# A change to a kernel

A Trainium2 kernel in raw Bass. Each change is traced through the code before it is run; then its result is given, and at the end why.

## The inputs

From the reference program:

~~~python
kernel_name = 'mk_gnn_ffn_d1_gnn_r32_635c2d'
~~~

The reference program's inputs, by name, type and shape:

~~~text
x: float32 [10000, 512]
src: int32 [5000]
dst: int32 [5000]
edge_type_2: int32 [5000]
L0_gnn_basis1: float32 [30, 512, 512]
L0_gnn_att1: float32 [2, 30]
L0_gnn_gate_w1: float32 [2, 512, 1]
L0_gnn_root1: float32 [512, 512]
L0_gnn_bias1: float32 [512]
L0_gnn_basis2: float32 [30, 512, 512]
L0_gnn_att2: float32 [2, 30]
L0_gnn_gate_w2: float32 [2, 512, 1]
L0_gnn_root2: float32 [512, 512]
L0_gnn_bias2: float32 [512]
L0_ffn_gate_w: float32 [8, 512]
L0_ffn_gate_b: float32 [8]
L0_ffn_sw1: float32 [2, 64, 512]
L0_ffn_sb1: float32 [2, 64]
L0_ffn_sw2: float32 [2, 512, 64]
L0_ffn_sb2: float32 [2, 512]
L0_ffn_rw1: float32 [8, 64, 512]
L0_ffn_rb1: float32 [8, 64]
L0_ffn_rw2: float32 [8, 512, 64]
L0_ffn_rb2: float32 [8, 512]
~~~

## The kernel

This version passes the check below. Parts that the changes do not touch are left out, as marked.

~~~python
from contextlib import ExitStack
import concourse.bass as bass
from concourse import mybir
F32 = mybir.dt.float32
F32R = mybir.dt.float32r
I32 = mybir.dt.int32
I16 = mybir.dt.int16
ALU = mybir.AluOpType
ACT = mybir.ActivationFunctionType
AX_X = mybir.AxisListType.X
P = 128
EPS = 1e-5
class Pos:
    def __init__(self, k, i=None, step=0):
        self.k, self.i, self.step = k, i, step
    def __add__(self, n):
        return Pos(self.k + n, self.i, self.step)
    def times(self, a, b=0):
        c = a * self.k + b
        return c if self.i is None else self.i * (a * self.step) + c
    def div(self, n):
        assert self.step % n == 0
        return Pos(self.k // n, self.i, self.step // n)
    def mod(self, n):
        assert self.step % n == 0
        return self.k % n
def wait(eng, sem, value):
    if not isinstance(value, int) or value > 0:
        eng.wait_ge(sem, value)
def gnn_moe_kernel(nc, x, src, dst, etype, basis, att, gate_w, root, bias,
                   moe_gate_wT, moe_gate_b, w1T, sb1, rb1, w2T, sb2, rb2, out):
# ... lines 32 to 37 stand in the diff
    FH = w1T.shape[1]
    FC = FH // P
    NT = N // P + 1
    TAIL = N - P
    NG = NT // 2
    assert N % P and NT == 2 * NG + 1 and NT % 8 == 7
    PW = 2 * P
    NPAIR = (E + R * (PW - 1)) // PW
    ET = 2 * NPAIR
    assert NPAIR % 2 == 1
    ER, EC = 125, E // 125
    ISUB = 120 // NB
    BP = NB * ISUB
# ... lines 51 to 68 stand in the diff
    src_rows = nc.dram_tensor("src_rows", (ET, P), I16, kind="Internal").ap()
    w_dram = [nc.dram_tensor(f"w_dram{l}", (R * ISUB, P, H), F32, kind="Internal").ap() for l in range(2)]
    ctx = ExitStack()
    with ctx:
        base = nc.sbuf_base + (-nc.sbuf_base) % 64
        top = [base]
        def place(name, shape, dt=F32, at=None):
            size = 2 if dt == I16 else 4
            for n in shape[1:]:
                size *= n
            if at is None:
                at = top[0]
                top[0] = at + size + (-size) % 32
            return nc.alloc_sbuf_tensor_at(name, shape, dt, offset=at), at + size + (-size) % 32
        def sb(name, shape, dt=F32):
            return place(name, shape, dt)[0]
# ... lines 85 to 87 left out
        before = sb("before", [P, P])
# ... lines 89 to 126 left out
        zeros = sb("zeros", [P, H])
        gw = sb("gw", [P, KC, NE])
# ... lines 129 to 132 left out
        b2 = sb("b2", [P, H])
        b2lo = sb("b2lo", [P, H])
        b2r = sb("b2r", [P, H], F32R)
        lo_row = sb("lo_row", [P, 1])
# ... lines 137 to 144 stand in the diff
        wevac, a4 = place("wevac", [P, 2, 2, H], at=a3)
        th_b, a5 = place("th_b", [P, 2, H], F32R, at=a3)
        tl_b, a6 = place("tl_b", [P, 2, H], F32R, at=a5)
        assert a6 <= a4 and e3 <= a3 <= e4
        late = max(e4, a4)
        top[0] = late
        root2h, root2l = sb("root2h", [P, KC, H], F32R), sb("root2l", [P, KC, H], F32R)
        root2_end = top[0]
        wrh, wrl = sb("wrh", [P, R * ISUB, H], F32R), sb("wrl", [P, R * ISUB, H], F32R)
        m_at = top[0]
# ... lines 155 to 192 stand in the diff
        qnmr = sb("qnmr", [P, 2, QT])
        lg = sb("lg", [P, QT, NE])
        lg2 = sb("lg2", [P, QT, NE])
# ... lines 196 to 199 left out
        pr = sb("pr", [P, QT, NE])
        mx8 = sb("mx8", [P, QT, 8])
        topv = sb("topv", [P, QT, 8])
        rest = sb("rest", [P, QT, NE])
# ... lines 204 to 210 stand in the diff
        def sem(name):
            return ctx.enter_context(nc.semaphore(name))
# ... lines 213 to 218 left out
        s_zero_rows = sem("trash_rows_zeroed")
        s_chain = sem("vector_chain")
# ... lines 221 to 237 left out
        s_tp = sem("transposed")
        s_hi = sem("hi_written")
        s_lo = sem("lo_written")
        s_mm = sem("product_done")
        s_y = sem("y_written")
# ... lines 243 to 248 stand in the diff
        s_gate = sem("gate_logit")
        s_sig = sem("gate_value")
        s_eh = sem("gated_hi")
        s_el = sem("gated_lo")
        s_scat = [sem(f"scattered{j}") for j in range(2)]
        s_bin = [sem(f"basis_loaded{i}") for i in range(2)]
        s_w = sem("w_rows_formed")
# ... lines 256 to 258 left out
        s_wh = sem("w_hi")
        s_wlo = sem("w_lo")
# ... lines 261 to 273 left out
        s_ewh = sem("expert_weights_hi")
        s_ewl = sem("expert_weights_lo")
        s_sm2 = sem("moe_small_loaded")
        s_qs = sem("moe_small_made")
        s_zin = [sem(f"z_loaded{i}") for i in range(4)]
        s_xr = [sem(f"x_loaded{i}") for i in range(2)]
        s_zx = sem("z_plus_x")
# ... lines 281 to 302 left out
        def wait_apart(eng, sem, value):
            wait(eng, sem, value)
# ... lines 305 to 323 stand in the diff
                self.layer = LAYER[phase]
                self.T = t + START[phase]
                self.n = t + NODES_BEFORE[phase]
                self.g = t.div(2)
                self.gg = t.div(2) + (NG + 1) * self.layer
# ... lines 329 to 337 left out
        def scattered(eng, layer):
            for j in range(2):
                eng.wait_ge(s_scat[j], 16 * NPAIR * (layer + 1))
# ... lines 341 to 352 left out
        def walk(eng, phase, step):
            stop = CS
            for t in range(8):
                step(Step(phase, Pos(t)))
            with eng.Fori(1, stop // 8) as i:
                for k in range(8):
# ... lines 359 to 371 stand in the diff
            pairs = table[0:2 * P * NG, :].rearrange("(g p j) d -> g p j d", p=P, j=2)
            if g.i is None:
# ... lines 374 to 379 stand in the diff
            for q in range(4):
                group(Pos(q))
            with eng.Fori(1, NQ // 4 - 1) as i:
# ... lines 383 to 392 left out
        def _(sp):
            def load_pair(phase, g):
                gg = g + (NG + 1) * LAYER[phase]
                tiles = 1 if g.i is None and g.k == NG else 2
                table = x if phase == SA else y1
                sp.dma_start(xin[:, gg.mod(4), 0:tiles, :], pair_rows(table, g, tiles)).then_inc(s_xin[gg.mod(4)], 16)
            def load_basis(layer, c):
                rows = basis[layer].rearrange("b (s i) o -> (b s) i o", s=ISUB)
                sl = slice(4 * c.k, 4 * c.k + 4) if c.i is None else bass.ds(c.times(4), 4)
                cg = c + CS * layer
                for q in (slice(0, BMAIN), slice(BMAIN, BP)):
                    sp.dma_start(basis_t[q, cg.mod(2), :, :], rows[q, sl, :]).then_inc(s_bin[cg.mod(2)], 16)
            def store_w(layer, u):
                ug = u + CS // 2 * layer
                wait(sp, s_wv, ug.times(2, 2))
                rows = w_dram[layer].rearrange("m (u c j) o -> u j m c o", c=2, j=4)
                for j in range(4):
                    if u.i is None:
                        dst_rows = rows[u.k, j]
                    else:
                        dst_rows = rows[bass.ds(u.times(1), 1), j].rearrange("u m c o -> m (u c) o")
                    sp.dma_start(dst_rows, wevac[32 * j:32 * j + R * ISUB, ug.mod(2), :, :]).then_inc(s_wst[ug.mod(2)], 16)
            def step(st):
                if st.phase == SC and st.t.i is None and st.t.k == 0:
                    scattered(sp, 0)
# ... lines 418 to 423 stand in the diff
                    more = st.t.i is not None or st.g.k + 4 <= NG
                    if st.phase == SC and st.t.i is None and st.g.k + 4 == NA // 2:
                        sp.wait_ge(s_late, 16 * LATE_DMAS)
                    if more:
                        if st.phase == SA:
                            wait(sp, s_norm, st.n.times(1, 2))
                        else:
                            wait(sp, s_tp, st.T.times(1, 2))
                        load_pair(st.phase, st.g + 4)
# ... lines 433 to 445 stand in the diff
                        sp.wait_ge(s_mm, C0)
                    rows = slice(4 * first, 4 * last)
                    sp.dma_start(wrl[rows, :, :].bitcast(F32),
                                 w_dram[st.layer].rearrange("m i o -> i m o")[rows]).then_inc(s_wl, 16)
            def store_pair(phase, g):
                gg = g + (NG + 1) * LAYER[phase]
# ... lines 452 to 468 stand in the diff
                sp.dma_start(t[:], a.rearrange("(p c) -> p c", p=ER)).then_inc(s_edges, 16)
            load_pair(SA, Pos(0))
            sp.dma_start(stage0[:], root[0].rearrange("(k p) o -> p k o", p=P)).then_inc(s_root[0], 16)
            for l in range(2):
                sp.dma_start(bias_b[l][:], bias[l].rearrange("(a d) -> a d", a=1).to_broadcast([P, H])).then_inc(s_small, 16)
                for s in range(R):
                    sp.dma_start(gatew[l][:, s, :], gate_w[l][s].rearrange("d a -> a d").to_broadcast([P, H])).then_inc(s_small, 16)
            for g in range(1, 4):
                load_pair(SA, Pos(g))
            for c in range(2):
                load_basis(0, Pos(c))
# ... lines 480 to 488 stand in the diff
            for c in range(1, FC):
                sp.dma_start(b1[:, c:c + 1], rb1[2 * c - 2:2 * c, :].rearrange("e (f a) -> (e f) a", a=1)).then_inc(s_sm2, 16)
            for i in range(3):
                sp.dma_start(b2[i * NR2:i * NR2 + NE, :], rb2).then_inc(s_sm2, 16)
                sp.dma_start(b2[i * NR2 + NE:(i + 1) * NR2, :], sb2).then_inc(s_sm2, 16)
            walk(sp, SA, step)
# ... lines 495 to 500 stand in the diff
            def q_rows(table, q):
                if q.i is None and q.k == NQ - 1:
                    return table[N - QLAST * P:N, :].rearrange("(p j) d -> p j d", j=QLAST)
# ... lines 504 to 514 left out
            def load_z(q):
                n = q_tiles(q)
                wait(sp, s_ost[q.mod(4)], q.div(4).times(16))
                sp.dma_start(zr[:, q.mod(4), 0:n, :], q_rows(z, q)).then_inc(s_zin[q.mod(4)], 16)
            def load_x(q):
                n = q_tiles(q)
                wait(sp, s_zx, q.times(1, -1))
                sp.dma_start(xr[:, q.mod(2), 0:n, :], q_rows(x, q)).then_inc(s_xr[q.mod(2)], 16)
            def store_group(q):
                n = q_tiles(q)
                wait(sp, s_oe, q.times(QT, n))
# ... lines 526 to 537 stand in the diff
                load_group(q + 3)
            walk_groups(sp, group)
# ... lines 540 to 543 left out
        def _(pool):
# ... lines 545 to 629 left out
            pool.dma_start(row_src[:],
                           src_rows.rearrange("(a t) p -> a (t p)", a=1).to_broadcast([P, ET * P])).then_inc(s_srcb, 16)
            def gather(pr):
                for e, t in ((pr.e, 2 * pr.u), (pr.e + 1, 2 * pr.u + 1)):
                    wait(pool, s_xn, e - 5)
                    pool.indirect_dma_start(out=gx[:, e % 6, :], out_offset=None, in_=x if pr.phase == SB else y1,
                                            in_offset=bass.IndirectOffsetOnAxis(ap=dst_slot[:, t:t + 1], axis=0))\
                        .then_inc(s_gx[e % 6], 16)
            def scatter(pr):
# ... lines 639 to 645 stand in the diff
                    wait(pool, s_scat[j], 16 * pr.U)
                for e, t in ((pr.e, 2 * pr.u), (pr.e + 1, 2 * pr.u + 1)):
                    pool.wait_ge(s_msg, e + 1)
# ... lines 649 to 683 left out
            pool.wait_ge(s_y, NT)
            again = P - N % P
            pool.dma_start(y1[TAIL + again:N, :], xn_e[again:P, 0, :], accum_op=ALU.add).then_inc(s_late, 16)
            pool.wait_ge(s_late, 16 * LATE_DMAS)
            for u in range(3):
                gather(Pair(SD, u))
            for u in range(-4, 0):
# ... lines 691 to 696 stand in the diff
                if not missing(q + 2):
                    group_rstd(q + 2)
# ... lines 699 to 703 left out
            def add_x(q):
                n = tiles_of(q)
                wait(pool, s_zin[q.mod(4)], q.div(4).times(16, 16))
# ... lines 707 to 714 stand in the diff
            walk_groups(pool, group)
        @block.scalar
        def _(act):
            act.wait_ge(s_root[0], 16)
            act.activation(root1h[:], stage0[:], ACT.Copy).then_inc(s_rooth, 1)
            def norm(st):
                par, j = st.gg.mod(4), st.t.mod(2)
                wait(act, s_stat, st.gg.times(1, 1))
                if st.phase == SL and st.t.k < NA + 2:
                    wait(act, s_tp, st.t.k - 1)
                else:
                    wait(act, s_tp, st.T.times(1, -1))
                act.activation(xn_a[:, st.t.mod(2), :], xin[:, par, j, :], ACT.Identity,
                               bias=nmr[:, par, j:j + 1], scale=rstd[:, par, j:j + 1]).then_inc(s_norm, 1)
            def hi(st):
# ... lines 730 to 736 stand in the diff
                    wait(act, s_tp, pr.T + b + 1)
                    wait(act, s_mm, pr.T - 2)
                    act.activation(th[pr.own][:, b, :], tpb[(pr.T + b) % 2][:], ACT.Copy).then_inc(s_hi, 1)
            def edge_xn(pr):
                for e in (pr.e, pr.e + 1):
                    s = e % 4
                    wait(act, s_el, e - 3)
# ... lines 744 to 766 left out
            def w_evac(c):
                u = c.div(2)
                wait(act, s_w, c.times(1, 1))
                if c.mod(2) == 0:
                    wait(act, s_wst[u.mod(2)], u.div(2).times(64))
                act.activation(wevac[:, u.mod(2), c.mod(2), :], wb[c.mod(2)][:], ACT.Copy).then_inc(s_wv, 1)
            def w_hi(layer, m):
                act.wait_ge(s_wl, 32 * (layer + 1))
# ... lines 775 to 786 stand in the diff
                    message(Pair(phase, u - 1), 1)
                if a1:
# ... lines 789 to 791 left out
                if a3:
                    edge_xn(a3)
# ... lines 794 to 802 stand in the diff
                if a1:
                    hi(a1)
                if a2 and st.phase == SA:
# ... lines 806 to 809 left out
                if c is not None:
                    w_evac(c)
                if st.t.i is None:
# ... lines 813 to 821 stand in the diff
            norm(Step(SA, Pos(1)))
            hi(Step(SA, Pos(0)))
            walk(act, SA, step)
# ... lines 825 to 827 left out
            message(Pair(SB, NPAIR - 1), 1)
            for st in late_steps:
                if not is_tail(st):
# ... lines 831 to 842 stand in the diff
                wait(act, s_qtp, q.times(KC))
                for j in range(n):
# ... lines 845 to 882 left out
            def group(q):
# ... lines 884 to 894 left out
                if not missing(q + 2):
                    q_norm(q + 2)
# ... lines 897 to 903 stand in the diff
            q_exp(Pos(0))
# ... lines 905 to 908 left out
        def _(pe):
            def product(out_ap, hi_t, lo_t, hi_m, lo_m, ks, start=True, stop=True):
                ks = list(ks)
                for k in ks:
                    for a, b in ((hi_t, hi_m), (lo_t, hi_m), (hi_t, lo_m)):
                        first = start and k == ks[0] and a is hi_t and b is hi_m
                        last = stop and k == ks[-1] and b is lo_m
                        ins = pe.matmul(out_ap, a(k), b(k), start=first, stop=last)
# ... lines 917 to 921 left out
            def transpose(st):
                s = st.T.mod(2)
                wait(pe, s_lo, st.T.times(1, -1))
                if st.layer == 0:
                    wait(pe, s_norm, st.n.times(1, 1))
                    source = xn_a[:, st.t.mod(2), :]
                else:
                    if st.t.mod(2) == 0:
                        wait(pe, s_xin[st.gg.mod(4)], st.gg.div(4).times(16, 16))
                    source = xin[:, st.gg.mod(4), st.t.mod(2), :]
                for k in range(KC):
                    ins = pe.transpose(tpb[s][:, k * P:(k + 1) * P], source[:, k * P:(k + 1) * P], ident[:])
                ins.then_inc(s_tp, 1)
            def edge_turn(pr):
                wait(pe, s_same, 2 * pr.U + 2)
                wait(pe, s_el, pr.e + 2)
                for b in range(2):
                    wait(pe, s_lo, pr.T + b - 1)
                    for k in (2 * b, 2 * b + 1):
                        o = tpb[(pr.T + b) % 2][:, (k % 2) * PW:(k % 2 + 1) * PW]
                        for j in range(2):
                            m = same[:, pr.U % 2, j, :]
                            pe.matmul(o, eh[:, j, k * P:(k + 1) * P], m, start=j == 0, stop=False)
                            ins = pe.matmul(o, el[:, j, k * P:(k + 1) * P], m, start=False, stop=j == 1)
                    ins.then_inc(s_tp, 1)
            def multiply(st):
                s = st.T.mod(2)
# ... lines 949 to 954 stand in the diff
                product(outb[s][:], lambda k: th_a[:, s, k * P:(k + 1) * P], lambda k: tl_a[:, s, k * P:(k + 1) * P],
                        lambda k: rh[:, k, :], lambda k: rl[:, k, :], range(KC)).then_inc(s_mm, 1)
            def edge_multiply(pr):
                wait(pe, s_lo, pr.T + 2)
                r = pe.value_load(rel[0:1, pr.u:pr.u + 1], min_val=0, max_val=R - 1)
                def w(t):
                    return lambda k: t[:, bass.ds(r * ISUB + k, 1), :].rearrange("p m o -> p (m o)")
                for j in range(2):
# ... lines 963 to 969 stand in the diff
            def w_rows(c, layer):
                wait(pe, s_bin[c.mod(2)], c.div(2).times(32, 32))
                wait(pe, s_wv, c.times(1, -1))
                for j in range(4):
                    ins = pe.matmul(wb[c.mod(2)][32 * j:32 * j + 32, :], att_block[layer][:], basis_t[:, c.mod(2), j, :],
                                    start=True, stop=True, tile_position=(0, 32 * j))
                ins.then_inc(s_w, 1)
# ... lines 977 to 1004 left out
            for st in late_steps:
# ... lines 1006 to 1016 stand in the diff
                n = tiles_of(q)
                if k == 0:
                    wait(pe, s_qn, q.times(QT, n))
                wait(pe, s_qtl, q.times(KC, k - 1))
                if k < 2:
                    wait(pe, s_oe, q.times(QT, k - 1 - QT))
                for j in range(n):
                    ins = pe.transpose(tpb[k % 2][:, j * P:(j + 1) * P], tn[:, j, k * P:(k + 1) * P], ident[:])
# ... lines 1025 to 1097 left out
        def _(dve):
            chained = [0]
            def link(ins):
                chained[0] += 1
                ins.then_inc(s_chain, 1)
                dve.wait_ge(s_chain, chained[0])
# ... lines 1104 to 1131 left out
            for l in range(2):
                link(dve.memset(att_block[l][:], 0.0))
                for r in range(R):
                    ins = dve.tensor_scalar(att_block[l][:, r * ISUB:(r + 1) * ISUB], sub_mask[:], att_c[:, l, r:r + 1],
                                            None, ALU.mult)
                link(ins)
            def pair_stats(st):
                par, j = st.gg.mod(4), st.t.mod(2)
                n = 1 if is_tail(st) else 2
                if j == 0:
                    wait(dve, s_xin[par], st.gg.div(4).times(16, 16))
# ... lines 1143 to 1145 left out
                    for i in range(n):
                        dve.bn_aggr(mv[:, par, i, :], bn[:, par, i, :]).then_inc(s_ag, 1)
# ... lines 1148 to 1154 stand in the diff
                    ins = dve.tensor_tensor(tl_a[:, s, :], tpb[s][:], th_a[:, s, :].bitcast(F32), ALU.subtract)
                ins.then_inc(s_lo, 1)
            def edge_turned_lo(pr):
                for b in range(2):
                    wait(dve, s_hi, pr.T + b + 1)
                    dve.tensor_tensor(tl[pr.own][:, b, :], tpb[(pr.T + b) % 2][:], th[pr.own][:, b, :].bitcast(F32),
# ... lines 1161 to 1174 stand in the diff
                    s = e % 4
                    wait(dve, s_gx[e % 6], 16 * (e // 6 + 1))
                    wait(dve, s_xn, e - 3)
# ... lines 1178 to 1204 left out
            def edge_same(pr):
                if pr.U > 1:
                    dve.wait_ge(s_tp, pr.T - 2 if pr.u > 1 else (pr.u + 1) * 2 + B0 + ET - 4)
                rows = row_src[:, pr.u * PW:(pr.u + 1) * PW]
# ... lines 1209 to 1212 left out
            def w_lo(layer, m):
                dve.wait_ge(s_wh, R * ISUB * layer + m + 1)
                dve.tensor_tensor(wrl[:, m, :], wrl[:, m, :].bitcast(F32), wrh[:, m, :].bitcast(F32),
# ... lines 1216 to 1225 stand in the diff
            def find_repeats(first, count):
                for t in range(first, first + count):
# ... lines 1228 to 1258 left out
            def step(st):
# ... lines 1260 to 1271 left out
                if st.t.i is None:
                    if st.phase == SA and st.t.k == 1:
                        dve.wait_ge(s_rooth, 2)
                        dve.tensor_tensor(root2l[:], stage1[:], root2h[:].bitcast(F32), ALU.subtract).then_inc(s_rootl, 1)
                    if st.phase == SA and st.t.k == TURN_AT + 1:
                        dve.wait_ge(s_turned, 1)
                        dve.tensor_copy(src_row16[:], bank[7][0:ET, 0:P]).then_inc(s_row16, 1)
                    if st.phase == SA and st.t.k == REPEATS_AT:
                        dve.wait_ge(s_srcb, 16)
                    if st.phase == SA and REPEATS_AT <= st.t.k < REPEATS_AT + ET // 3:
# ... lines 1282 to 1290 stand in the diff
                pair_stats(Step(SA, Pos(t)))
            dve.wait_ge(s_rooth, 1)
            dve.tensor_tensor(root1l[:], stage0[:], root1h[:].bitcast(F32), ALU.subtract).then_inc(s_rootl, 1)
# ... lines 1294 to 1300 left out
            for st in late_steps:
                if not is_tail(st):
                    lo(Step(SL, st.t + 1))
                y_out(st)
            lo(Step(SC, Pos(0)))
# ... lines 1306 to 1334 stand in the diff
                    if j == 0:
                        wait(dve, s_zx, q.times(1, 1))
                    dve.bn_stats(qbn[:, s, j, :], zr[:, q.mod(4), j, :]).then_inc(s_qbn, 1)
                if done:
                    n = tiles_of(q)
                    wait_apart(dve, s_qbn, q.times(QT, n))
                    for j in range(n):
                        dve.bn_aggr(qmv[:, s, j, :], qbn[:, s, j, :]).then_inc(s_qag, 1)
# ... lines 1343 to 1365 left out
            ROUTER = 14
# ... lines 1367 to 1403 left out
            def group(q):
# ... lines 1405 to 1416 left out
                chain, _ = steps(nxt, ROUTER)
                if not missing(nxt):
                    route_a(nxt, chain)
                q_out(q, 0)
                if not missing(nxt):
# ... lines 1422 to 1433 stand in the diff
            route_a(Pos(0), chain)
            q_stats(Pos(1), range(QT), True)
# ... lines 1436 to 1465 left out
~~~

## The check

Each version is built for the chip and then run in the instruction-level simulator with its race detector on. The run must end, and the outputs must be finite and agree with the reference within bounds. A version can fail by a data race, a semaphore race, a deadlock, NaN or inf, wrong values, a read of memory that it has not written, or a refusal by the build. The simulator fills memory that was never written with NaN and refuses most reads of bytes that still belong to an earlier tile.

## Change 1, to the kernel above

~~~diff
--- before.py
+++ after.py
@@ -32,6 +32,7 @@
     N, H = x.shape
     E = src.shape[0]
     KC = H // P
+    QT = 4
     NB = basis[0].shape[0]
     R = att[0].shape[0]
     NE = rb1.shape[0]
@@ -51,18 +52,18 @@
     BMAIN = BP // 16 * 16
     CS = P // 4
     EARLY = 28
-    TURN_AT, REPEATS_AT, W_SPLIT_AT = 34, 41, 68
+    TURN_AT, REPEATS_AT, W_SPLIT_AT = 34, 42, [68, 64]
     LEADS = {19: -4, 15: -3, 11: -2, 0: -1}
     TRASH = N
     NQ = N // (4 * P) + 1
-    QT = 4
     QLAST = 3
-    LATE = 5
-    NA = NT - LATE
-    assert NA % 2 == 0 and LATE < 8
-    A0, B0, L0, C0, D0 = 0, NA, NA + ET, NT + ET, 2 * NT + ET
-    SA, SB, SL, SC, SD = "A", "B", "late A", "C", "D"
-    NSTORE = [16 * ((NA // 2 + 1) // 2), 16 * (NA // 4)]
+    LATE, LATE2 = 5, 11
+    NA, NC = NT - LATE, NT - LATE2
+    assert NA % 2 == 0 and LATE < 8 and NC % QT == 0
+    A0, B0, L0, C0 = 0, NA, NA + ET, NT + ET
+    D0, E0 = C0 + NC, C0 + NC + ET
+    SA, SB, SL, SC, SD, SE = "A", "B", "late A", "C", "D", "late C"
+    FORMED = [0, 2]
     y1 = nc.dram_tensor("y1", (N + PW, H), F32, kind="Internal").ap()
     z = nc.dram_tensor("z", (N + PW, H), F32, kind="Internal").ap()
     records = nc.dram_tensor("records", (P * ET, 2), I32, kind="Internal").ap()
@@ -137,8 +138,10 @@
         common = top[0]
         w1h, e1 = place("w1h", [P, KC, FH], F32R, at=common)
         w1l, e2 = place("w1l", [P, KC, FH], F32R, at=e1)
-        w2h, e3 = place("w2h", [P, FC, H], F32R, at=e2)
-        w2l, e4 = place("w2l", [P, FC, H], F32R, at=e3)
+        w2l, e3 = place("w2l", [P, FC, H], F32R, at=e2)
+        w2h, e4 = place("w2h", [P, FC, H], F32R, at=e3)
+        stage_w1, _ = place("stage_w1", [P, KC, FH], at=e1)
+        stage_w2, _ = place("stage_w2", [P, FC, H], at=e2)
         root1h, a1 = place("root1h", [P, KC, H], F32R, at=common)
         root1l, a2 = place("root1l", [P, KC, H], F32R, at=a1)
         basis_t, a3 = place("basis_t", [BP, 2, 4, H], at=a2)
@@ -155,38 +158,44 @@
         row_src = sb("row_src", [P, ET * P], I16)
         stage0, s1 = place("stage0", [P, KC, H], at=m_at)
         assert s1 <= top[0]
+        late_out, _ = place("late_out", [P, 2, H], at=m_at)
         xy_at = top[0]
         xin = sb("xin", [P, 4, 2, H])
+        yout_at = top[0]
         yout = sb("yout", [P, 2, 2, H])
-        stage_w1, s3 = place("stage_w1", [P, KC, FH], at=xy_at)
-        stage_w2, s4 = place("stage_w2", [P, FC, H], at=s3)
-        assert s4 <= top[0]
+        xn_at = top[0]
         xn_a = sb("xn_a", [P, 2, H])
         th_a, tl_a = sb("th", [P, 2, H], F32R), sb("tl", [P, 2, H], F32R)
         xe_at = top[0]
         gx = sb("gx", [P, 6, H])
         xn_e = sb("xn_e", [P, 4, H])
+        eh_at = top[0]
         eh, el = sb("eh", [P, 2, H], F32R), sb("el", [P, 2, H], F32R)
+        same_at = top[0]
         same = sb("same", [P, 2, 2, PW], F32R)
         msg = sb("msg", [P, 4, H])
         stage1, s2 = place("stage1", [P, KC, H], at=xe_at)
         assert s2 <= top[0]
+        scratch_at = top[0]
         scratch = sb("scratch", [P, H])
         assert top[0] <= nc.sbuf_usable_end, (top[0], nc.sbuf_usable_end)
         th, tl = (th_a, th_b), (tl_a, tl_b)
-        top[0] = late
-        xr = sb("xr", [P, 2, QT, H])
-        assert top[0] <= root2_end
-        zr = sb("zr", [P, 4, QT, H])
-        tn = sb("tn", [P, QT, H])
-        tth, ttl = sb("tth", [P, 2, KC, QT * P], F32R), sb("ttl", [P, 2, KC, QT * P], F32R)
-        gel = sb("gel", [P, 2, QT * P])
-        gsc = sb("gsc", [P, 2, QT * P])
-        gth, gtl = sb("gth", [P, FC, QT * P], F32R), sb("gtl", [P, FC, QT * P], F32R)
-        cwt = sb("cwt", [P, 2, QT * P], F32R)
+        xr, f1 = place("xr", [P, 2, QT, H], at=xe_at)
+        cwt, f2 = place("cwt", [P, 2, QT * P], F32R, at=f1)
+        tn, f3 = place("tn", [P, QT, H], at=eh_at)
+        zr, f4 = place("zr", [P, 4, QT, H], at=root2_end)
+        tth, f5 = place("tth", [P, 2, KC, QT * P], F32R, at=late)
+        ttl, f6 = place("ttl", [P, 2, KC, QT * P], F32R, at=xy_at)
+        gel, f7 = place("gel", [P, 2, QT * P], at=yout_at)
+        gsc, f8 = place("gsc", [P, 2, QT * P], at=f7)
+        gth, f9 = place("gth", [P, FC, QT * P], F32R, at=m_at)
+        gtl, f10 = place("gtl", [P, FC, QT * P], F32R, at=xn_at)
+        lgt, f11 = place("lgt", [P, QT * P], at=f10)
+        assert f2 <= eh_at and f3 <= same_at and f4 <= m_at and f5 <= root2_end
+        assert f6 <= yout_at and f8 <= xn_at and f9 <= xy_at and f11 <= xe_at
+        top[0] = same_at
         gwp = sb("gwp", [P, KC, P], F32R)
         lgs = sb("lgs", [P, QT, NE])
-        lgt = sb("lgt", [P, QT * P])
         qbn = sb("qbn", [P, 2, QT, 6])
         qmv = sb("qmv", [P, 2, QT, 2])
         qrstd = sb("qrstd", [P, 2, QT])
@@ -204,7 +213,7 @@
         cw = sb("cw", [P, QT, NE])
         cwh = sb("cwh", [P, QT, NE], F32R)
         cw3 = sb("cw3", [P, QT, 3, NR2])
-        assert top[0] <= nc.sbuf_usable_end, (top[0], nc.sbuf_usable_end)
+        assert top[0] <= scratch_at, (top[0], scratch_at)
         bank = [ctx.enter_context(nc.psum_tensor(f"bank{i}", [P, 512], F32)) for i in range(8)]
         tpb, outb, wb, cnt = bank[0:2], bank[2:4], bank[4:6], bank[6]
         downb = [*wb, *tpb]
@@ -243,6 +252,7 @@
         s_msg = sem("message_written")
         s_ystore = [sem(f"y_stored{i}") for i in range(2)]
         s_late = sem("late_rows_added")
+        s_late2 = [sem(f"late_rows_added{i}") for i in range(5)]
         s_gx = [sem(f"gathered{i}") for i in range(6)]
         s_est = sem("edge_stats_known")
         s_xn = sem("edge_rows_normalised")
@@ -305,19 +315,20 @@
             if not isinstance(value, int):
                 eng.sem_inc(s_apart[0 if eng.engine == mybir.EngineType.DVE else 1], 1)
         def phase_of(S):
-            for name, t0, t1 in ((SA, 0, NA), (SL, NA, NT), (SC, 0, NT)):
+            for name, t0, t1 in ((SA, 0, NA), (SL, NA, NT), (SC, 0, NC), (SE, NC, NT)):
                 if START[name] + t0 <= S < START[name] + t1:
                     return name, S - START[name]
             return None, 0
-        START = {SA: A0, SB: B0, SL: L0 - NA, SC: C0, SD: D0}
-        NODES_BEFORE = {SA: 0, SL: 0, SC: NT}
+        START = {SA: A0, SB: B0, SL: L0 - NA, SC: C0, SD: D0, SE: E0 - NC}
+        NODES_BEFORE = {SA: 0, SL: 0, SC: NT, SE: NT}
         PAIRS_BEFORE = {SB: 0, SD: NPAIR}
-        LAYER = {SA: 0, SB: 0, SL: 0, SC: 1, SD: 1}
-        LAST = {SA: NA - 1, SC: NT - 1}
+        LAYER = {SA: 0, SB: 0, SL: 0, SC: 1, SD: 1, SE: 1}
+        LAST = {SA: NA - 1, SC: NC - 1}
+        STORES = [[(n // 2 + 1 - i) // 2 for i in range(2)] for n in (NA, NC)]
         def stored(i, layer):
-            return NSTORE[i] + 16 * (NG + 1) // 2 * layer
+            return 16 * sum(STORES[l][i] for l in range(layer + 1))
         def buffer_free(i, gg):
-            return gg.div(2).times(16, NSTORE[i] - 16 * (NG + 1) // 2 if gg.k > NG else 0)
+            return gg.div(2).times(16, 16 * (STORES[0][i] - (NG + 1) // 2) if gg.k > NG else 0)
         class Step:
             def __init__(self, phase, t):
                 self.phase, self.t = phase, t
@@ -359,13 +370,14 @@
                     step(Step(phase, Pos(k, i, 8)))
             for t in range(stop, LAST[phase] + 1):
                 step(Step(phase, Pos(t)))
-        zero_rows = [(y1, r) for r in range(NA * P, N + PW, P)] + [(z, r) for r in range(N, N + PW, P)]
-        zero_stores = len(zero_rows)
+        zero_rows = [[(y1, r) for r in range(NA * P, N + PW, P)], [(z, r) for r in range(NC * P, N + PW, P)]]
         LATE_DMAS = (LATE + 1) // 2
+        def chunk_end(layer):
+            return 2 * (CS - FORMED[layer])
         def w_step(st):
-            if st.t.mod(2) == 0 or (st.t.i is None and st.t.k >= 2 * CS):
+            if st.phase not in LAST or st.t.mod(2) == 0 or (st.t.i is None and st.t.k >= chunk_end(st.layer)):
                 return None
-            return st.t.div(2) + CS * st.layer
+            return st.t.div(2) + (FORMED[st.layer] + CS * st.layer)
         def pair_rows(table, g, tiles):
             if tiles == 1:
                 return table[TAIL:N, :].rearrange("(p j) d -> p j d", j=1)
@@ -374,6 +386,14 @@
                 return pairs[g.k]
             return pairs[bass.ds(g.times(1), 1)].rearrange("g p j d -> p (g j) d")
         late_steps = [Step(SL, Pos(t)) for t in range(NA, NT)]
+        late2_steps = [Step(SE, Pos(t)) for t in range(NC, NT)]
+        LATE2_PAIRS = range(NC // 2, NG)
+        def late2_buffer(g):
+            k = (g - NC // 2) % 4
+            return (yout[:, k % 2, :, :], k) if k < 2 else ((xn_a, late_out)[k - 2][:, :, :], k)
+        def late2_added(eng):
+            for k in range(5):
+                eng.wait_ge(s_late2[k], 16 * (len(LATE2_PAIRS[k::4]) if k < 4 else 1))
         def is_tail(st):
             return st.t.i is None and st.t.k == NT - 1
         def walk_groups(eng, group):
@@ -418,6 +438,10 @@
                     for g in range(4):
                         sp.wait_ge(s_norm, min(NT, 2 * (NG - 3 + g) + 2))
                         load_pair(SC, Pos(g))
+                    for c in range(FORMED[1]):
+                        sp.wait_ge(s_w, CS + c + 1)
+                        load_basis(1, Pos(c + 2))
+                    store_w(1, Pos(0))
                 j = st.t.mod(2)
                 c = w_step(st)
                 if j == 0:
@@ -433,13 +457,13 @@
                     if (st.t.i is not None or st.t.k > 1):
                         store_pair(st.phase, st.g + (-1))
                 if c is not None:
-                    if st.t.i is not None or st.t.k < 2 * CS - 4:
+                    if st.t.i is not None or st.t.k < chunk_end(st.layer) - 4:
                         wait(sp, s_w, c.times(1, 1))
-                        load_basis(st.layer, st.t.div(2) + 2)
+                        load_basis(st.layer, st.t.div(2) + (FORMED[st.layer] + 2))
                     if st.t.mod(4) == 3:
-                        store_w(st.layer, st.t.div(4))
-                if st.t.i is None and st.t.k in (2 * CS - 3, 2 * CS + 1):
-                    first, last = (0, EARLY) if st.t.k < 2 * CS else (EARLY, CS)
+                        store_w(st.layer, st.t.div(4) + FORMED[st.layer] // 2)
+                if st.t.i is None and st.t.k - chunk_end(st.layer) in (-3, 1):
+                    first, last = (0, EARLY) if st.t.k < chunk_end(st.layer) else (EARLY, CS)
                     for i in range(2):
                         sp.wait_ge(s_wst[i], 64 * (CS // 4 * st.layer + last // 4))
                     if st.layer:
@@ -452,17 +476,17 @@
                 tiles = 1 if g.i is None and g.k == NG else 2
                 n = g.times(2, tiles + NODES_BEFORE[phase])
                 wait(sp, s_y, n)
-                if tiles == 1:
-                    before_gg = gg + (-1)
-                    sp.wait_ge(s_ystore[before_gg.mod(2)], buffer_free(before_gg.mod(2), before_gg) + 16)
                 table = y1 if phase == SA else z
+                assert tiles == 2
                 sp.dma_start(pair_rows(table, g, tiles), yout[:, gg.mod(2), 0:tiles, :]).then_inc(s_ystore[gg.mod(2)], 16)
+            def zero_late_rows(layer):
+                for table, r in zero_rows[layer]:
+                    n = min(P, N + PW - r)
+                    sp.dma_start(table[r:r + n, :], zeros[0:n, :]).then_inc(s_zero_rows, 16)
             def flush_stores(phase):
                 store_pair(phase, Pos(LAST[phase] // 2))
             def load_experts():
                 sp.wait_ge(s_mm, D0)
-                for i in range(2):
-                    sp.wait_ge(s_ystore[i], stored(i, 1))
                 sp.dma_start(stage_w1[:], w1T.rearrange("(k p) f -> p k f", p=P)).then_inc(s_stw, 16)
                 sp.dma_start(stage_w2[:], w2T.rearrange("(c p) d -> p c d", p=P)).then_inc(s_stw, 16)
             for t, a in ((e_type, etype), (e_src, src), (e_dst, dst)):
@@ -480,9 +504,7 @@
             sp.dma_start(stage1[:], root[1].rearrange("(k p) o -> p k o", p=P)).then_inc(s_root[1], 16)
             sp.wait_ge(s_const, 1)
             sp.dma_start(records.rearrange("(p t) c -> p t c", p=P), fill_rec[:]).then_inc(s_fill, 16)
-            for table, r in zero_rows:
-                n = min(P, N + PW - r)
-                sp.dma_start(table[r:r + n, :], zeros[0:n, :]).then_inc(s_zero_rows, 16)
+            zero_late_rows(0)
             sp.dma_start(gw[:], moe_gate_wT.rearrange("(k p) e -> p k e", p=P)).then_inc(s_sm2, 16)
             sp.dma_start(gbias[:], moe_gate_b.rearrange("(a e) -> a e", a=1).to_broadcast([P, NE])).then_inc(s_sm2, 16)
             sp.dma_start(b1[:, 0:1], sb1.rearrange("n (f a) -> (n f) a", a=1)).then_inc(s_sm2, 16)
@@ -495,6 +517,7 @@
             flush_stores(SA)
             for c in range(2):
                 load_basis(1, Pos(c))
+            zero_late_rows(1)
             walk(sp, SC, step)
             flush_stores(SC)
             load_experts()
@@ -526,12 +549,18 @@
                 if n != QT:
                     sp.wait_ge(s_ost[(q.k - 1) % 4], 16 * ((q.k - 1) // 4 + 1))
                 sp.dma_start(q_rows(out, q), zr[:, q.mod(4), 0:n, :]).then_inc(s_ost[q.mod(4)], 16)
+            sp.wait_ge(s_xn, 2 * ET)
+            sp.wait_ge(s_el, 2 * ET)
             for q in range(2):
                 load_x(Pos(q))
+            for g in range(NG - 1, NG + 1):
+                sp.wait_ge(s_tp, Step(SE, Pos(2 * (g - 4) + 1)).T.k + 1)
+                load_pair(SE, Pos(g))
             scattered(sp, 1)
             for q in range(2):
                 load_z(Pos(q))
             load_group(Pos(2))
+            late2_added(sp)
             def group(q):
                 if q.i is not None or q.k > 0:
                     store_group(q + (-1))
@@ -639,7 +668,7 @@
                 if pr.u == 0:
                     if pr.phase == SB:
                         pool.wait_ge(s_sidx, 1)
-                        pool.wait_ge(s_zero_rows, 16 * zero_stores)
+                    pool.wait_ge(s_zero_rows, 16 * sum(len(zero_rows[l]) for l in range(pr.layer + 1)))
                     for i in range(2):
                         pool.wait_ge(s_ystore[i], stored(i, pr.layer))
                 for j in range(2):
@@ -691,6 +720,10 @@
                 ahead(SD, u)
             edges(SD)
             scattered(pool, 1)
+            def add_late2(g):
+                rows, k = late2_buffer(g)
+                pool.wait_ge(s_y, NT + 2 * g + 2)
+                pool.dma_start(pair_rows(z, Pos(g), 2), rows, accum_op=ALU.add).then_inc(s_late2[k], 16)
             def group(q):
                 if not missing(q + 3):
                     add_x(q + 3)
@@ -707,8 +740,14 @@
                 wait(pool, s_xr[q.mod(2)], q.div(2).times(16, 16))
                 zq = zr[:, q.mod(4), 0:n, :]
                 pool.tensor_tensor(zq, zq, xr[:, q.mod(2), 0:n, :], ALU.add).then_inc(s_zx, 1)
+            for g in LATE2_PAIRS[:4]:
+                add_late2(g)
             group_rstd(Pos(0))
             add_x(Pos(1))
+            for g in LATE2_PAIRS[4:]:
+                add_late2(g)
+            pool.wait_ge(s_y, 2 * NT)
+            pool.dma_start(z[TAIL + again:N, :], scratch[again:P, :], accum_op=ALU.add).then_inc(s_late2[4], 16)
             group_rstd(Pos(1))
             pool.wait_ge(s_cw3, 1)
             add_x(Pos(2))
@@ -730,7 +769,7 @@
                 wait(act, s_tp, st.T.times(1, 1))
                 wait(act, s_mm, st.T.times(1, -1))
                 s = st.T.mod(2)
-                f = ACT.Relu if st.phase == SC else ACT.Copy
+                f = ACT.Relu if st.layer else ACT.Copy
                 act.activation(th_a[:, s, :], tpb[s][:], f).then_inc(s_hi, 1)
             def edge_hi(pr):
                 for b in range(2):
@@ -775,12 +814,10 @@
                 act.activation(wrh[:, m, :], wrl[:, m, :].bitcast(F32), ACT.Copy).then_inc(s_wh, 1)
             def expert_hi(n):
                 act.wait_ge(s_stw, 32)
-                if n < FC:
-                    o, i = w1h[:].rearrange("p k f -> p (k f)"), stage_w1[:].rearrange("p k f -> p (k f)")
-                else:
-                    o, i = w2h[:].rearrange("p k f -> p (k f)"), stage_w2[:].rearrange("p k f -> p (k f)")
-                m = n % FC
-                act.activation(o[:, 512 * m:512 * m + 512], i[:, 512 * m:512 * m + 512], ACT.Copy).then_inc(s_ewh, 1)
+                o, i = (w1h, stage_w1) if n < FC else (w2h, stage_w2)
+                m = slice(512 * (n % FC), 512 * (n % FC) + 512)
+                o, i = (t[:].rearrange("p k f -> p (k f)")[:, m] for t in (o, i))
+                act.activation(o, i, ACT.Copy).then_inc(s_ewh, 1)
             def pair_step(phase, u):
                 a1, a2, a3 = (pair_at(phase, u + n) for n in (1, 2, 3))
                 if u > 0:
@@ -794,9 +831,7 @@
                 if u >= 0:
                     message(Pair(phase, u), 0)
                 if phase == SD and u >= NPAIR - 5:
-                    n = 2 * (u - (NPAIR - 5))
-                    expert_hi(n)
-                    expert_hi(n + 1)
+                    expert_hi(u - (NPAIR - 5))
             def step(st):
                 a1, a2 = later(st, 1), later(st, 2)
                 lead = lead_in(st)
@@ -813,9 +848,9 @@
                     if st.phase == SA and st.t.k == 1:
                         act.wait_ge(s_root[1], 16)
                         act.activation(root2h[:], stage1[:], ACT.Copy).then_inc(s_rooth, 1)
-                    if W_SPLIT_AT <= st.t.k < W_SPLIT_AT + R * ISUB // 2:
+                    if 0 <= st.t.k - W_SPLIT_AT[st.layer] < R * ISUB // 2:
                         for m in range(2):
-                            w_hi(st.layer, 2 * (st.t.k - W_SPLIT_AT) + m)
+                            w_hi(st.layer, 2 * (st.t.k - W_SPLIT_AT[st.layer]) + m)
                 if lead:
                     pair_step(*lead)
             norm(Step(SA, Pos(0)))
@@ -831,12 +866,14 @@
                     hi(Step(SL, st.t + 1))
                 if st.t.k + 2 < NT:
                     norm(Step(SL, st.t + 2))
+            for c in range(FORMED[1]):
+                w_evac(Pos(CS + c))
             hi(Step(SC, Pos(0)))
             walk(act, SC, step)
             for u in range(NPAIR):
                 pair_step(SD, u)
+            hi(late2_steps[0])
             message(Pair(SD, NPAIR - 1), 1)
-            scattered(act, 1)
             def q_norm(q):
                 n = tiles_of(q)
                 wait(act, s_qst, q.times(1, 1))
@@ -897,7 +934,13 @@
                 if not missing(nxt):
                     q_exp(nxt)
                     q_weights(nxt)
+            for i in range(LATE2):
+                if i + 1 < LATE2:
+                    hi(late2_steps[i + 1])
+                if i < FC:
+                    expert_hi(FC + i)
             q_norm(Pos(0))
+            late2_added(act)
             for k in range(KC):
                 q_hi(Pos(0), k)
             q_logits(Pos(0))
@@ -949,6 +992,8 @@
                 wait(pe, s_lo, st.T.times(1, 1))
                 if st.phase == SL and st.t.k < NA + 2:
                     pe.wait_ge(s_msg, ET - 1 + st.t.k - NA)
+                elif st.phase == SE and st.t.k < NC + 2:
+                    pe.wait_ge(s_msg, 2 * ET - 1 + st.t.k - NC)
                 else:
                     wait(pe, s_y, st.n.times(1, -1))
                 rh, rl = (root1h, root1l) if st.layer == 0 else (root2h, root2l)
@@ -963,7 +1008,7 @@
                     if pr.u:
                         pe.wait_ge(s_msg, pr.e + j - 1)
                     else:
-                        pe.wait_ge(s_y, (NT + NT if pr.layer else NA) - 1 + j)
+                        pe.wait_ge(s_y, (NT + NC if pr.layer else NA) - 1 + j)
                     def turned(t):
                         return lambda k: t[pr.own][:, k // 2, (k % 2) * PW + j * P:(k % 2) * PW + (j + 1) * P]
                     product(outb[(pr.T + j) % 2][:], turned(th), turned(tl), w(wrh), w(wrl), range(KC)).then_inc(s_mm, 1)
@@ -1006,11 +1051,19 @@
                 if not is_tail(st):
                     transpose(Step(SL, st.t + 1))
                 multiply(st)
+            for c in range(FORMED[1]):
+                w_rows(Pos(CS + c), 1)
             transpose(Step(SC, Pos(0)))
             walk(pe, SC, step)
             for u in range(NPAIR):
                 pair_step(SD, u)
+            transpose(late2_steps[0])
+            for st in late2_steps:
+                if not is_tail(st):
+                    transpose(Step(SE, st.t + 1))
+                multiply(st)
             scattered(pe, 1)
+            pe.wait_ge(s_y, 2 * NT)
             pe.wait_ge(s_ewl, 2 * FC)
             pe.wait_ge(s_qs, 1)
             def q_transpose(q, k):
@@ -1148,7 +1201,7 @@
             def lo(st):
                 wait(dve, s_hi, st.T.times(1, 1))
                 s = st.T.mod(2)
-                if st.phase == SC:
+                if st.layer:
                     ins = dve.scalar_tensor_tensor(out=tl_a[:, s, :], in0=tpb[s][:], scalar=0.0, in1=th_a[:, s, :].bitcast(F32),
                                                    op0=ALU.max, op1=ALU.subtract)
                 else:
@@ -1161,14 +1214,21 @@
                                       ALU.subtract).then_inc(s_lo, 1)
             def y_out(st):
                 wait(dve, s_mm, st.T.times(1, 1))
-                apart = st.phase == SL and is_tail(st)
-                if st.t.mod(2) == 0 and not apart:
+                apart = is_tail(st)
+                if st.phase == SE and st.t.mod(2) == 0 and st.g.k - 4 in LATE2_PAIRS and not apart:
+                    dve.wait_ge(s_late2[0], 16)
+                elif st.t.mod(2) == 0 and not apart:
                     wait(dve, s_ystore[st.gg.mod(2)], buffer_free(st.gg.mod(2), st.gg))
                 if st.t.i is None and st.t.k == 0 and st.phase == SA:
                     dve.wait_ge(s_small, 16 * 2 * (R + 1))
                 if st.t.i is None and st.t.k in (0, 2) and st.phase == SC:
                     dve.wait_ge(s_late, 16 * LATE_DMAS)
-                target = xn_e[:, 0, :] if apart else yout[:, st.gg.mod(2), st.t.mod(2), :]
+                if apart:
+                    target = scratch[:] if st.layer else xn_e[:, 0, :]
+                elif st.phase == SE:
+                    target = late2_buffer(st.g.k)[0][:, st.t.mod(2), :]
+                else:
+                    target = yout[:, st.gg.mod(2), st.t.mod(2), :]
                 dve.tensor_tensor(target, outb[st.T.mod(2)][:], bias_b[st.layer][:], ALU.add).then_inc(s_y, 1)
             def edge_stats(pr):
                 for e in (pr.e, pr.e + 1):
@@ -1216,10 +1276,7 @@
                                   ALU.subtract).then_inc(s_wlo, 1)
             def expert_lo(n):
                 dve.wait_ge(s_ewh, n + 1)
-                if n < FC:
-                    o, i, h = w1l, stage_w1, w1h
-                else:
-                    o, i, h = w2l, stage_w2, w2h
+                o, i, h = (w1l, stage_w1, w1h) if n < FC else (w2l, stage_w2, w2h)
                 m = slice(512 * (n % FC), 512 * (n % FC) + 512)
                 o, i, h = (t[:].rearrange("p k f -> p (k f)")[:, m] for t in (o, i, h))
                 dve.tensor_tensor(o, i, h.bitcast(F32), ALU.subtract).then_inc(s_ewl, 1)
@@ -1282,9 +1339,9 @@
                         find_repeats(3 * (st.t.k - REPEATS_AT), 3)
                     if st.phase == SA and st.t.k == REPEATS_AT + ET // 3:
                         scatter_rows()
-                    if W_SPLIT_AT <= st.t.k < W_SPLIT_AT + R * ISUB // 2:
+                    if 0 <= st.t.k - W_SPLIT_AT[st.layer] < R * ISUB // 2:
                         for m in range(2):
-                            w_lo(st.layer, 2 * (st.t.k - W_SPLIT_AT) + m)
+                            w_lo(st.layer, 2 * (st.t.k - W_SPLIT_AT[st.layer]) + m)
                 if lead:
                     pair_step(*lead)
             for t in range(2):
@@ -1306,29 +1363,26 @@
             walk(dve, SC, step)
             for u in range(NPAIR):
                 pair_step(SD, u)
-            dve.wait_ge(s_mm, D0 + ET)
-            for n in range(FC, 2 * FC):
-                expert_lo(n)
-            dve.wait_ge(s_sm2, 16 * (2 + FC + 6))
-            link(dve.tensor_copy(b2r[:], b2[:]))
-            link(dve.tensor_tensor(b2lo[:], b2[:], b2r[:].bitcast(F32), ALU.subtract))
-            link(dve.tensor_tensor(b2lo[:], b2lo[:], b2r[:].bitcast(F32), ALU.subtract))
-            dve.scalar_tensor_tensor(out=b2r[:], in0=b2lo[:], scalar=lo_row[:, 0:1], in1=b2r[:].bitcast(F32),
-                                     op0=ALU.mult, op1=ALU.add).then_inc(s_chain, 1)
-            chained[0] += 1
-            dve.wait_ge(s_chain, chained[0])
-            scattered(dve, 1)
-            dve.memset(topv[:], -1.0)
-            for k in range(KC):
-                dve.tensor_copy(gwp[:, k, :], zeros[:, 0:P])
-            for i in range(2):
-                ins = dve.tensor_copy(cwt[:, i, :], zeros[:])
-            link(ins)
-            link(dve.tensor_copy(gwp[:, :, 0:NE], gw[:]))
-            dve.tensor_tensor(gwp[:, :, NE:2 * NE], gw[:], gwp[:, :, 0:NE].bitcast(F32), ALU.subtract)
-            dve.memset(cw3[:, :, 0:2, :], 1.0)
-            dve.memset(cw3[:, :, 2, :], 0.0).then_inc(s_qs, 1)
-            dve.wait_ge(s_qs, 1)
+            def bias_rows():
+                dve.wait_ge(s_sm2, 16 * (2 + FC + 6))
+                link(dve.tensor_copy(b2r[:], b2[:]))
+                link(dve.tensor_tensor(b2lo[:], b2[:], b2r[:].bitcast(F32), ALU.subtract))
+                link(dve.tensor_tensor(b2lo[:], b2lo[:], b2r[:].bitcast(F32), ALU.subtract))
+                link(dve.scalar_tensor_tensor(out=b2r[:], in0=b2lo[:], scalar=lo_row[:, 0:1], in1=b2r[:].bitcast(F32),
+                                              op0=ALU.mult, op1=ALU.add))
+            def router_tiles():
+                scattered(dve, 1)
+                dve.memset(topv[:], -1.0)
+                for k in range(KC):
+                    dve.tensor_copy(gwp[:, k, :], zeros[:, 0:P])
+                for i in range(2):
+                    ins = dve.tensor_copy(cwt[:, i, :], zeros[:])
+                link(ins)
+                link(dve.tensor_copy(gwp[:, :, 0:NE], gw[:]))
+                dve.tensor_tensor(gwp[:, :, NE:2 * NE], gw[:], gwp[:, :, 0:NE].bitcast(F32), ALU.subtract)
+                dve.memset(cw3[:, :, 0:2, :], 1.0)
+                dve.memset(cw3[:, :, 2, :], 0.0).then_inc(s_qs, 1)
+                dve.wait_ge(s_qs, 1)
             def q_stats(q, js, done):
                 s = q.mod(2)
                 for j in js:
@@ -1422,12 +1476,28 @@
                     route_b(nxt, chain)
                 for j in range(1, tiles_of(q)):
                     q_out(q, j)
-            dve.wait_ge(s_xr[0], 16)
-            dve.wait_ge(s_zin[0], 16)
-            for j in range(QT):
-                ins = dve.tensor_tensor(zr[:, 0, j, :], zr[:, 0, j, :], xr[:, 0, j, :], ALU.add)
-            ins.then_inc(s_zx, 1)
-            q_stats(Pos(0), range(QT), True)
+            def add_first():
+                dve.wait_ge(s_xr[0], 16)
+                dve.wait_ge(s_zin[0], 16)
+                for j in range(QT):
+                    ins = dve.tensor_tensor(zr[:, 0, j, :], zr[:, 0, j, :], xr[:, 0, j, :], ALU.add)
+                ins.then_inc(s_zx, 1)
+            lo(late2_steps[0])
+            for i, st in enumerate(late2_steps):
+                if not is_tail(st):
+                    lo(Step(SE, st.t + 1))
+                y_out(st)
+                if i < FC:
+                    expert_lo(FC + i)
+                elif i == FC:
+                    bias_rows()
+                elif i == FC + 1:
+                    router_tiles()
+                elif i == FC + 2:
+                    add_first()
+                elif i == FC + 3:
+                    q_stats(Pos(0), range(QT), True)
+            late2_added(dve)
             for k in range(KC):
                 q_lo(Pos(0), k)
             chain, _ = steps(Pos(0), ROUTER)
~~~

### Trace

1. The hunks in order.
- Constants: `QT` moves up, `LATE2 = 11`, `NC = NT - LATE2`, `D0`, `E0`, phase `SE`, `FORMED = [0, 2]`, `REPEATS_AT` and `W_SPLIT_AT`.
- SBUF: `w2l`/`w2h` swap, the stages move onto `w1l`/`w2l`, `late_out` is added, and the MoE tiles are placed over graph tiles.
- Semaphores: five `s_late2`.
- Helpers: `STORES`, `stored`, `buffer_free`, per-layer `zero_rows`, `chunk_end`, `w_step`, `late2_steps`, `late2_buffer`, `late2_added`.
- SP: chunks 0 and 1 of layer 1 are formed early, `zero_late_rows` is split, `load_experts` loses its store waits, and x/z loads gain waits and carry pairs 38 and 39.
- Pool: the `s_zero_rows` threshold becomes per layer, and `add_late2` with the tail add is new.
- ACT: relu by layer, one `expert_hi` per pair step, late `hi` steps.
- PE: early `w_rows`, late C multiplies, new `s_y` values.
- DVE: `y_out` targets and waits, expert splits and router setup moved among the late steps.

2. Sizes. `t[:, bass.ds(r * ISUB + k, 1), :]` with k over KC and `w_dram` of P rows gives ISUB = KC = 4, H = 512. Old `expert_hi` covered n = 0..9, so FC = 5. The bound `f4 <= m_at` needs 32768 bytes of `zr` inside `wrh`+`wrl`, 16384 bytes per R, so R is at least 2. The split at 64 must end by NC-1. R = 2 and NT = 79 (79 % 8 = 7) fit every printed constant: NG = 39, NA = 74, NC = 68. The split then takes t = 64..67, inside phase C.

3. Expert placement. Relative to `common`: `w1h` 0..10240, `w1l` and `stage_w1` 10240..20480, `w2l` and `stage_w2` 20480..30720, `w2h` 30720..40960. `a3` is 32768, so `e3 <= a3 <= e4` holds. Does a stage load land on live basis data? `sp.wait_ge(s_mm, D0)` follows the last C product. `w_rows` comes earlier on PE, and the Trainium skill's TensorE page says matmuls complete in program order. Closed. The in-place subtraction reads and writes the same element after `s_ewh`, so it is ordered.

4. Does `w2h` overwrite `th_b`/`tl_b` while the last edge pair is read? ACT runs `hi(late2_steps[1])` before `expert_hi(FC)`. Its wait is `s_mm >= T - 1` = E0, which counts all edge products. Closed.

5. Formed chunks. Layer 1 has `chunk_end` = 60. In C, t = 1 gives chunk 0 + 2 + 32 = 34, t = 31 gives 49, t = 59 gives 63. Chunks 32 and 33 are formed before C. The last basis load is at t = 55, chunk 27 + 4 = 31 of the layer. `store_w` at t = 3 uses u = 1, and at t = 59 u = 15. `store_w(1, Pos(0))` supplies u = 0, so sixteen stores exist. The counts agree.

6. Zero rows. Layer 0 issues its zero DMAs on `s_zero_rows`, and `zero_late_rows(1)` issues more after `flush_stores(SA)`, which waits only on `s_y`. Pool's layer 0 wait is `16 * len(zero_rows[0])`. Can the second batch fill that count before the first has landed? The printed SP lines between them wait on no zero DMA. The DMA page says that completion is not FIFO per issuing engine and that two in-flight DMAs sharing a semaphore can fill a wait early. Omitted Pool lines might matter. This stays open as a possible semaphore race; in ordinary timing the first batch lands long before.

7. Store counts. `STORES` for n = NA = 74: 37 pairs, [19, 18]. For n = NC = 68: 34 pairs, [17, 17]. C stores pairs 0..33 with gg = 40..73, seventeen even and seventeen odd. `s_ystore[0]` therefore ends at 16 * (19 + 17) = 576, and `s_ystore[1]` at 16 * 35 = 560. `stored(i, 1)` gives the same totals.

8. `buffer_free(i, gg)` is `16 * (gg // 2) + 16 * (STORES[0][i] - 20)` for gg > 39. First C trip, gg = 40: 16 * (20 - 1) = 304 = 16 * 19, all even A stores. Middle, gg = 60: 16 * 29, which is 19 plus ten C stores. Last in C, gg = 73: 16 * (36 - 2) = 544, met by 18 + 16. All are reachable.

9. The same function in the late C steps. `y_out` reads:
`if st.phase == SE and st.t.mod(2) == 0 and st.g.k - 4 in LATE2_PAIRS and not apart:` wait on `s_late2[0]`, then
`elif st.t.mod(2) == 0 and not apart: wait(dve, s_ystore[st.gg.mod(2)], buffer_free(st.gg.mod(2), st.gg))`.
`LATE2_PAIRS` is 34..38.
- t = 68, g = 34, gg = 74: 16 * (37 - 1) = 576. Met exactly, right for `yout[:, 0]`.
- t = 70, g = 35, gg = 75: 16 * (37 - 2) = 560. Met exactly.
- t = 72, g = 36, gg = 76: g - 4 = 32 is outside `LATE2_PAIRS`, so the `elif` runs. The value is 16 * (38 - 1) = 592.
`s_ystore[0]` never passes 576.

10. Does anything else raise `s_ystore[0]` by 16? The printed increment stands in `store_pair`, called only by SP's `step` and `flush_stores` for A and C. Late pairs leave through Pool's `add_late2`, which increments `s_late2[k]`. The pair 36 target is `xn_a`, which no store uses, so no store would follow. The layer 0 late steps ask only 16 * 18 and 16 * 19, both met, so that phase does not show the gap. The result does not hinge on NT = 79: pair NC/2 takes the last count of its parity and pair NC/2 + 2 asks one more.

11. Consequence. DVE stops at t = 72 with `s_y` short. PE's late multiplies wait on `s_y`, as does Pool's `pool.wait_ge(s_y, NT + 2 * g + 2)` for g = 36. SP waits in `late2_added`, and ACT waits for `s_tp`/`s_mm`. No queue can raise `s_ystore[0]`.

12. Remaining places, briefly. `late_out` lies over `row_src` at `m_at`; its first write would come at g = 37, after the stop. The last pair's operand tile depends on an omitted `own` line; NPAIR is odd, which fits first and last pair sharing a tile.

13. Weighing. The step 6 race is possible and depends on what the detector orders. The wait for 592 against a final 576 is certain on every schedule. The forecast is a hang in the late C phase, with a semaphore race as the alternative.

Verdict before the run: it deadlocks (chance of passing: 4 in 100).

### Result

The version deadlocked.

~~~text
DeadlockException: Deadlock detected!
simulate(): machine quiescent with 13 timeline(s) still parked — deadlock:
  The program has branches, so an instruction said to be still to come may never run.
  Core 0: DVE is stuck at I-17075 (TensorTensor, kernel.py:1232): y_stored0 (Sem136) is 576 and must be >= 592. Everything found on this core that adds to it has run; SP I-1023 (DMACopy, kernel.py:481) is the last in program order.
  Core 0: PE is stuck at I-11971 (EventSemaphore, just before kernel.py:959): lo_written (Sem132) is 237 and must be >= 238. DVE I-17079 (TensorScalarPtr, kernel.py:1205) would add 1, but comes 2 instructions after I-17075, where DVE is stuck; 4 more instructions would add to it.
  Core 
~~~

## Trying a fix

Steps 9 to 11 found it: DVE's `y_stored0` stands at 576 and needs 592, PE starves behind it; the message is cut there. Pairs 36 and 37 use no `yout` slot, so both must skip this wait. Step 6's early-filled count is closed by an SP wait.

~~~diff
--- before.py
+++ after.py
@@ -518,4 +518,5 @@
             for c in range(2):
                 load_basis(1, Pos(c))
+            sp.wait_ge(s_zero_rows, 16 * len(zero_rows[0]))
             zero_late_rows(1)
             walk(sp, SC, step)
@@ -1218,5 +1219,5 @@
                 if st.phase == SE and st.t.mod(2) == 0 and st.g.k - 4 in LATE2_PAIRS and not apart:
                     dve.wait_ge(s_late2[0], 16)
-                elif st.t.mod(2) == 0 and not apart:
+                elif st.t.mod(2) == 0 and not apart and (st.phase != SE or st.g.k < NC // 2 + 2):
                     wait(dve, s_ystore[st.gg.mod(2)], buffer_free(st.gg.mod(2), st.gg))
                 if st.t.i is None and st.t.k == 0 and st.phase == SA:
~~~

Pairs 34 and 35 keep their reachable store waits, pair 38 keeps `s_late2[0]`, and pairs 36 and 37 go to `xn_a` and `late_out` with no wait. The new SP wait counts DMAs already issued, so it cannot block. No SBUF total changes. The risk is what the stop hid: reuse of `row_src` bytes and the router tiles laid over graph tiles. Printed waits appear to order these, so a pass is likelier than not. Chance of passing: 75 in 100.

The patched version passed the check.

The check passes, which confirms that the `y_stored0` wait was what stopped the run; the patched version was not run on a chip. The second hunk, in `y_out`, cures the deadlock and gives up no needed order. The first makes SP wait until the first zero batch has landed before it issues the second; its need is not proven. A zero-row semaphore per layer would be another way to keep the two counts apart.

## Why change 1 failed

A wait on a count can pass only if the program contains enough increments; this rule is the code's own arithmetic. Before the change every C pair went out through `store_pair`, so each buffer wait had its earlier store. Late pairs leave through `add_late2`, which raises other semaphores. As `xn_a` and `late_out` have no earlier store to wait for, dropping the wait is a cure. A chip would hang too: no instruction supplies the missing 16.

The trace in hindsight. The forecast of a hang was right: steps 9 and 10 decided it, and both hold. Step 11 names PE's `s_y` wait, but the message has PE held on `s_lo`, a wait that comes before it in `multiply`. Its placing of SP in `late2_added` is a guess, since `load_group(Pos(2))` comes earlier and its body is left out. The constants of step 2 were inferred, and the message's counts fit them.

The failing run reported only the deadlock, not the possible race of step 6. The patched version orders the second batch's increments after those that Pool's layer 0 wait counts, which makes them safe for that wait. Step 12's `own` question rested on a left-out line; the patched version leaves that code alone and passes.

To carry over. When some iterations of a loop move to another output buffer and another completion semaphore, compare each remaining buffer-free wait with the final total of its semaphore, especially for iterations whose buffer the old stores never used.
